# A change to a kernel

A Trainium2 kernel in raw Bass. Each change is traced through the code before it is run; then its result is given, and at the end why.

## The inputs

From the reference program:

~~~python
kernel_name = 'mk_adj_preln_d2_adj_r2_f7a256'
~~~

The reference program's inputs, by name, type and shape:

~~~text
x: float32 [4096, 512]
adj: float32 [4096, 4096]
L0_gnn_key: float32 [4096, 512]
L0_gnn_value: float32 [4096, 512]
L0_gnn_Wq: float32 [512, 512]
L0_gnn_bq: float32 [512]
L0_gnn_Wk: float32 [512, 512]
L0_gnn_bk: float32 [512]
L0_gnn_Wv: float32 [512, 512]
L0_gnn_bv: float32 [512]
L0_gnn_Wm: float32 [512, 512]
L0_gnn_bm: float32 [512]
L1_gnn_weight: float32 [512, 512]
L1_gnn_bias: float32 [512]
~~~

## The kernel

This version passes the check below. Parts that the changes do not touch are left out, as marked.

~~~python
import concourse.bass as bass
from concourse import mybir
F32 = mybir.dt.float32
F16 = mybir.dt.float16
BF16 = mybir.dt.bfloat16
I32 = mybir.dt.int32
ALU = mybir.AluOpType
ACT = mybir.ActivationFunctionType
AX_X = mybir.AxisListType.X
AX_XY = mybir.AxisListType.XY
RMAX = bass.bass_isa.ReduceOp.max
RADD = bass.bass_isa.ReduceOp.add
P = 128
N = 4096
D = 512
DB = D // P
NT = N // P
GT = 4
NG = NT // GT
# ... lines 20 to 23 left out
KB = 1024
EPS = 1e-5
NEAR_ZERO = 1e-5
MASKED = -1e9
H_SCALE = 256.0
# ... lines 29 to 32 left out
SUPPORT_SCALE = 1.0 / (H_SCALE * D)
def wait_from(eng, sem, count):
    if not isinstance(count, int) or count > 0:
        eng.wait_ge(sem, count)
class Chain:
    def __init__(self, eng, sem):
        self.eng, self.sem, self.base, self.k = eng, sem, 0, 0
    def mark(self, ins):
        self.k += 1
        return ins.then_inc(self.sem, 1)
    def settle(self):
        self.eng.wait_ge(self.sem, self.base + self.k)
    def rebase(self, base):
        self.base, self.k = base, 0
def program(nc, x, adj, key, value, wq, bq, wk, bk, wv, bv, wm, bm, w1, b1, out):
    from contextlib import ExitStack
    ctx = ExitStack()
    with ctx:
        def sb(name, shape, dt):
            return ctx.enter_context(nc.sbuf_tensor(name, shape, dt))
        def sem(name):
            return ctx.enter_context(nc.semaphore(name))
        q_scr = nc.dram_tensor("q_scr", (NT, P, 2 * DB * P), F16, kind="Internal").ap()
        w2_scr = nc.dram_tensor("w2_scr", (P, DB * 2 * D), F16, kind="Internal").ap()
        w1_scr = nc.dram_tensor("w1_scr", (P, DB * 2 * D), F16, kind="Internal").ap()
        o_scr = nc.dram_tensor("o_scr", (N, D), F32, kind="Internal").ap()
        x1_scr = nc.dram_tensor("x1_scr", (N, D), F32, kind="Internal").ap()
        KR = sb("key_region", [P, 16 * KB], F32)
        VR = sb("value_region", [P, 16 * KB], F32)
        R = sb("work_region", [P, 18 * KB], F32)
        def view(region, kb, size_kb, dt):
            w = region[:, kb * KB // 4:(kb + size_kb) * KB // 4]
            return w if dt == F32 else w.bitcast(dt)
        KT = view(KR, 0, 64, F16).rearrange("p (h a n) -> p h a n", h=2, a=DB)
        VV = view(VR, 0, 64, F16).rearrange("p (t h d) -> p t h d", h=2, d=D)
        def wview(region, kb):
            return view(region, kb, 8, F32).rearrange("p (a d) -> p a d", a=DB)
        wq_s, wk_s, wv_s, wm_s, wmT, m32 = [wview(KR, 8 * n) for n in range(6)]
# ... lines 71 to 87 stand in the diff
        pT = view(R, 56, 4, F16).rearrange("p (b t h n) -> p b t h n", b=2, t=4, h=2)
        qT = [view(R, 64 + 2 * n, 2, F16).rearrange("p (h a n) -> p h a n", h=2, a=DB) for n in range(2)]
# ... lines 90 to 100 left out
        SUP = view(KR, 0, 64, F16).rearrange("p (t h d) -> p t h d", h=2, d=D)
# ... lines 102 to 111 left out
        ident32 = sb("ident32", [P, P], F32)
# ... lines 113 to 117 left out
        kmx = sb("kmx", [P, 2, NG], F32)
        mx = sb("mx", [P, 6], F32)
        gmx = sb("gmx", [P, 6], F32)
        fl = sb("fl", [P, 8], F32)
        sc = sb("sc", [P, 16], F32)
        cq = sb("cq", [P, DB], F32)
        r_s = sb("r_s", [P, NT], F32)
# ... lines 125 to 130 stand in the diff
        linv = sb("linv", [P, 4], F32)
        miss = sb("miss", [P, NT], F32)
        miss2 = sb("miss2", [P, 2], F32)
        flag = sb("flag", [P, 1], I32)
        (G_M, G_Q, G_K, G_V, G_W2, G_W1, S_Q, S_R, G_QK, G_ALL, I_G, THR, BIG, I_O, I_S, R0) = range(16)
        def col(n):
            return sc[:, n:n + 1]
        PS = ctx.enter_context(nc.psum_tensor("ps", [P, 8, D], F32))
        def bank(n):
            return PS[:, n, :]
        def bank16(n, dt=F16):
            return PS[:, n, :].bitcast(dt).rearrange("p (t n) -> p t n", n=P)
        wqk_in, wvm_in, w1_in, bias_in = sem("wqk_in"), sem("wvm_in"), sem("w1_in"), sem("bias_in")
# ... lines 144 to 151 stand in the diff
        var_made, std_made, xn_made, h_hi, h_lo, r_made = [sem(n) for n in (
# ... lines 153 to 159 stand in the diff
        q_in = [sem(f"q_in{b}") for b in range(2)]
        scores_full, scores_scaled, hidden_found, scores_masked, max_chunk, shift_made = [sem(s) for s in (
            "scores_full", "scores_scaled", "hidden_found", "scores_masked", "max_chunk", "shift_made")]
        exp_made, p_hi, p_lo, pT_made, pT_evacuated = sem("exp_made"), sem("p_hi"), sem("p_lo"), sem("pT_made"), sem("pT_evacuated")
        context_full, context_made, context_stored, dve_att = sem("context_full"), sem("context_made"), sem("context_stored"), sem("dve_att")
        sum_made, inverse_made, abs_made = sem("sum_made"), sem("inverse_made"), sem("abs_made")
# ... lines 166 to 180 left out
        fix_loaded, fix_made, fix_stored, rounded6 = sem("fix_loaded"), sem("fix_made"), sem("fix_stored"), sem("rounded6")
        block = ctx.enter_context(nc.Block())
        def rows(t, n=1):
            return bass.ds(t * P, n * P)
        def group_rows(t, g):
# ... lines 186 to 198 stand in the diff
            step((1, 0), (0, 1))
            with eng.Fori(1, NT // 2 - 1) as j:
                step((j, 1), (j, 0))
                step((j + 1, 0), (j, 1))
# ... lines 203 to 209 stand in the diff
            def pair(j):
# ... lines 211 to 217 stand in the diff
            step(None, None, (last, 1))
        @block.sync
        def _(sp):
# ... lines 221 to 224 left out
                    sp.dma_start(bcol[:, n, :], v.rearrange("(a p) -> p a", p=P)).then_inc(bias_in, 16)
            sp.dma_start(xg[0], group_rows(x, 0)).then_inc(x_loaded[0], 16)
# ... lines 227 to 273 stand in the diff
            def attention_loads(j, b):
                t = 2 * j + b
# ... lines 276 to 278 left out
                sp.dma_start(qT[b], q_scr[bass.ds(t, 1)].rearrange("o p (h a n) -> p (o h) a n", h=2, a=DB)).then_inc(q_in[b], 16)
# ... lines 280 to 288 left out
            sp.wait_ge(context_full, NT)
            sp.wait_ge(exp_made, HC * NT)
            sp.dma_start(view(VR, 0, 8, F16), w2_scr).then_inc(proj_w_in, 16)
            sp.dma_start(view(VR, 8, 8, F16), w1_scr).then_inc(proj_w_in, 16)
            sp.dma_start(b1_b, b1.rearrange("(a d) -> a d", a=1).to_broadcast([P, D])).then_inc(proj_w_in, 16)
            sp.wait_ge(weights_stored, 32)
            sp.wait_ge(context_stored, 16 * NT)
            def projection_loads(j, b):
                g = 2 * j + b
                wait_from(sp, o_hi, g)
                wait_from(sp, o_lo, g)
                sp.dma_start(o_in, group_rows(o_scr, g)).then_inc(o_loaded, 16)
# ... lines 301 to 348 left out
        def _(pool):
# ... lines 350 to 353 left out
            for m in (ident32, ident16, identb):
                pool.affine_select(out=m[:], in_=m[:], compare_op=ALU.not_equal, fill=1.0, base=0,
# ... lines 356 to 376 stand in the diff
                    pool.wait_ge(x4_loaded[a[1]], 16 * a[0] + 16)
                    for s in range(GT):
                        pool.tensor_tensor(xs[a[1]][:, s, :], xs[a[1]][:, s, :], b2_b[:], ALU.add).then_inc(xb_made, 1)
                if g:
                    k = idx(g)
                    wait_from(pool, x1b_stored, 16 * k)
# ... lines 383 to 392 stand in the diff
        def _(pe):
            item = [0]
# ... lines 395 to 430 left out
            pe.wait_ge(weight_evacuated, item[0])
            for d in range(DB):
# ... lines 433 to 477 stand in the diff
                if g >= 2 or not isinstance(t, int) or t:
                    pe.wait_ge(pT_evacuated, TG * t + g)
# ... lines 480 to 491 left out
            def attention_step(s, c):
# ... lines 493 to 508 left out
                    p_transposes(idx(c), 0)
# ... lines 510 to 515 stand in the diff
                        last = context_products(t, g)
# ... lines 517 to 540 left out
            def projection_step(a, g, d):
# ... lines 542 to 551 left out
                if g:
# ... lines 553 to 562 stand in the diff
                if g == 0:
# ... lines 564 to 616 left out
        @block.scalar
# ... lines 618 to 675 stand in the diff
                act.copy(pT[:, g % 2], bank16(4 + g % 2).rearrange("p (t h) n -> p t h n", h=2)).then_inc(pT_evacuated, 1)
            def attention_step(s, c):
# ... lines 678 to 685 left out
                def exponentials(n):
# ... lines 687 to 691 left out
                    act.activation(p32[:, n % 2, :], tt[s[1]][:, n * SC:(n + 1) * SC], ACT.Exp,
                                   bias=nbias[:, 2:3], scale=col(I_G), accum_out=rsum[:, n:n + 1]).then_inc(exp_made, 1)
                def upper_parts(n):
                    t = idx(s)
                    if n == 0 and not c:
                        act.wait_ge(weights_stored, 32)
                    act.wait_ge(exp_made, HC * t + n + 1)
                    if c:
                        act.wait_ge(pT_made, TG * idx(c) + 2 * n + 2)
                    act.copy(phl[:, 0, n * SC:(n + 1) * SC], p32[:, n % 2, :]).then_inc(p_hi, 1)
# ... lines 702 to 726 left out
            def support_upper(g, s):
                act.wait_ge(support_full, GT * g + s + 1)
                act.activation(SUP[:, bass.ds(GT * g + s, 1), 0, :].rearrange("p t d -> p (t d)"), bank(6 + s % 2), ACT.Copy,
                               scale=SUPPORT_SCALE).then_inc(support_hi, 1)
            def projection_step(a, g, d):
# ... lines 732 to 743 left out
                if g:
                    act.wait_ge(xn4_made, GT * idx(g) + GT)
                    wait_from(act, h2T_made, GT * idx(g))
                    act.activation(h2hl[:, 0], xs[g[1]], ACT.Relu).then_inc(h2_hi, 1)
                if d:
                    for s in range(1, GT):
# ... lines 750 to 759 stand in the diff
                    act.copy(aT[:, g % 2], bank16(4 + g % 2, BF16)).then_inc(aT_evacuated, 1)
            with act.Fori(0, NT) as t:
# ... lines 762 to 769 left out
        def _(dve):
# ... lines 771 to 778 left out
            def powers_below(first, last, scales):
# ... lines 780 to 783 left out
                own.settle()
                own.mark(dve.reciprocal(gmx[:, first:last], fl[:, first:last]))
# ... lines 786 to 791 stand in the diff
            dve.wait_ge(maxima_shared, 1)
            own.mark(dve.tensor_scalar(sc[:, R0:R0 + 1], gmx[:, 0:1], float(D), gmx[:, 1:2], ALU.mult, ALU.add))
# ... lines 794 to 800 left out
            dve.tensor_copy(fl[:, 6:7], fl[:, 0:1]).then_inc(scales_made, 1)
            dve.wait_ge(weight_hi, 1)
            for a in range(DB):
# ... lines 804 to 854 stand in the diff
            dve.wait_ge(w1_in, 16)
            dve.wait_ge(wvm_in, 48)
            own.mark(dve.tensor_tensor(b2_b[:], b2_b[:], bm_b, ALU.add))
# ... lines 858 to 863 stand in the diff
            own.settle()
            own.mark(dve.tensor_scalar(col(S_R), col(G_QK), 1.0 / H_SCALE, None, ALU.mult))
# ... lines 866 to 871 left out
            own.mark(dve.tensor_scalar(col(I_O), fl[:, 3:4], TOP ** -2, fl[:, 4:5], ALU.mult, ALU.mult))
            own.mark(dve.tensor_scalar(col(I_S), fl[:, 5:6], D / TOP, None, ALU.mult))
# ... lines 874 to 893 stand in the diff
                dve.wait_ge(abs_made, HC * t + m + 1)
                dve.tensor_scalar(p32[:, m % 2, :], p32[:, m % 2, :], col(THR), col(BIG),
                                  ALU.is_lt, ALU.mult).then_inc(hidden_found, 1)
                dve.wait_ge(hidden_found, HC * t + m + 1)
                dve.tensor_tensor(wide, wide, p32[:, m % 2, :], ALU.add).then_inc(scores_masked, 1)
# ... lines 899 to 945 left out
            def projection_step(a, g, d):
# ... lines 947 to 984 left out
                if g:
                    dve.wait_ge(h2_hi, k + 1)
                    dve.scalar_tensor_tensor(h2hl[:, 1].rearrange("p s d -> p (s d)"), X.rearrange("p s d -> p (s d)"), 0.0,
                                             h2hl[:, 0].rearrange("p s d -> p (s d)"), ALU.max, ALU.subtract).then_inc(h2_lo, 1)
# ... lines 989 to 998 stand in the diff
                t = 2 * j + b
# ... lines 1000 to 1005 left out
                dve.scalar_tensor_tensor(unequal, tt[b], 0.0, a_bf[:, b, :], ALU.add, ALU.not_equal,
                                         accum_out=miss[:, bass.ds(t, 1)]).then_inc(adj_compared, 1)
# ... lines 1008 to 1061 left out
~~~

## The check

Each version is built for the chip and then run in the instruction-level simulator with its race detector on. The run must end, and the outputs must be finite and agree with the reference within bounds. A version can fail by a data race, a semaphore race, a deadlock, NaN or inf, wrong values, a read of memory that it has not written, or a refusal by the build. The simulator fills memory that was never written with NaN and refuses most reads of bytes that still belong to an earlier tile. The race detector takes semaphore waits and drains, with what follows from them, as order. Queue order serves between TensorE's matmuls and transposes, except in the row-tile case below; on another engine it does not order a compute instruction's write after an earlier compute instruction's read, whatever the distance. It also counts as data races, when nothing orders them, two engines on one PSUM bank and 32-partition quadrant, reads included; two matmuls from different row tiles of one tiling mode into one bank and quadrant; and two Pool instructions in which different Q7 cores both read or both write the same 16 partitions, the cores being counted from each operand's start partition. A wait on an engine's compute instruction covers its earlier compute instructions. Most reads of SBUF or PSUM bytes last written under another tensor's name are refused, padding included.

## Change 1, to the kernel above

~~~diff
--- before.py
+++ after.py
@@ -71,17 +71,17 @@
         bkb = view(KR, 48, 2, F32).rearrange("p (a n) -> p a n", a=DB)
         bvb = view(KR, 50, 2, F32).rearrange("p (a n) -> p a n", a=DB)
         bm_b = view(KR, 52, 2, F32)
-        w232, w1_s = wview(R, 56), wview(R, 64)
+        w232, w1_s = wview(KR, 54), wview(KR, 24)
         key32 = view(VR, 0, 64, F32).rearrange("p (t d) -> p t d", d=D)
-        junk = view(KR, 40, 4, BF16).rearrange("p (s d) -> p s d", s=GT)
+        junk = view(R, 60, 4, BF16).rearrange("p (s d) -> p s d", s=GT)
         xg = [view(R, 8 * n, 8, F32).rearrange("p (s d) -> p s d", s=GT) for n in range(2)]
-        hT = view(R, 16, 8, F16).rearrange("p (h a n) -> p h a n", h=2, a=DB)
+        hT = [view(r, kb, 8, F16).rearrange("p (h a n) -> p h a n", h=2, a=DB) for r, kb in ((KR, 0), (R, 16))]
         mhl = view(R, 24, 8, F16).rearrange("p (a h d) -> p a h d", a=DB, h=2)
         qst = view(R, 32, 8, F16).rearrange("p (s h a n) -> p s h a n", s=GT, h=2, a=DB)
         q32 = view(R, 40, 4, F32).rearrange("p (b n) -> p b n", b=2)
         u_b = view(R, 44, 2, F32)
-        value_in = [view(R, kb, 8, F32).rearrange("p (s d) -> p s d", s=GT) for kb in (48, 32)]
-        whl = view(R, 40, 8, F16).rearrange("p (a h d) -> p a h d", a=DB, h=2)
+        value_in = [view(R, kb, 8, F32).rearrange("p (s d) -> p s d", s=GT) for kb in (48, 56, 32, 40)]
+        w2hl, w1hl = [view(R, kb, 8, F16).rearrange("p (a h d) -> p a h d", a=DB, h=2) for kb in (56, 64)]
         tt = [view(R, 16 * n, 16, F32) for n in range(2)]
         phl = view(R, 32, 16, F16).rearrange("p (h m) -> p h m", h=2)
         p32 = view(R, 48, 8, F32).rearrange("p (b m) -> p b m", b=2)
@@ -125,6 +125,7 @@
         stats = sb("stats", [P, GT, 6], F32)
         mv = sb("mv", [P, GT, 2], F32)
         rs = sb("rs", [P, GT], F32)
+        mean_rs = sb("mean_rs", [P, GT], F32)
         rsum = sb("rsum", [P, HC], F32)
         rmax = sb("rmax", [P, HC], F32)
         nbias = sb("nbias", [P, 4], F32)
@@ -144,8 +145,8 @@
         ident_zero, ident_made, cols_spread = sem("ident_zero"), sem("ident_made"), sem("cols_spread")
         weight_product, weight_evacuated = sem("weight_product"), sem("weight_evacuated")
         maxima_made, maxima_shared, dve_own, scales_made = sem("maxima_made"), sem("maxima_shared"), sem("dve_own"), sem("scales_made")
-        weight_hi, weight_scaled, weight_lo, weights_stored = [sem(n) for n in (
-            "weight_hi", "weight_scaled", "weight_lo", "weights_stored")]
+        weight_hi, weight_lo, weights_stored, rs_made = [sem(n) for n in (
+            "weight_hi", "weight_lo", "weights_stored", "rs_made")]
         x_loaded = [sem(f"x_loaded{b}") for b in range(2)]
         key_loaded = [sem(f"key_loaded{b}") for b in range(2)]
         vscan_in, key_scanned, value_scanned = sem("vscan_in"), sem("key_scanned"), sem("value_scanned")
@@ -153,7 +154,7 @@
             "var_made", "std_made", "xn_made", "h_hi", "h_lo", "r_made")]
         hT_made, q_product, q32_made, q_hi, q_lo, q_stored = [sem(n) for n in (
             "hT_made", "q_product", "q32_made", "q_hi", "q_lo", "q_stored")]
-        value_loaded = [sem(f"value_loaded{b}") for b in range(2)]
+        value_loaded = [sem(f"value_loaded{b}") for b in range(4)]
         keyT_made, key_hi, key_lo, value_hi, value_lo = [sem(n) for n in (
             "keyT_made", "key_hi", "key_lo", "value_hi", "value_lo")]
         adj_in = [sem(f"adj_in{b}") for b in range(2)]
@@ -186,13 +187,17 @@
             return t[bass.ds(g * (GT * P), GT * P), :].rearrange("(s p) d -> p s d", p=P)
         def idx(tile):
             return 2 * tile[0] + tile[1]
-        def query_steps(eng, step):
-            step((0, 0), None)
-            step((0, 1), (0, 0))
-            with eng.Fori(1, NG // 2) as j:
-                step((j, 0), (j - 1, 1))
-                step((j, 1), (j, 0))
-            step(None, (NG // 2 - 1, 1))
+        def split_keys_and_values(keys, values, between=None):
+            keys(0)
+            values(0)
+            if between:
+                between()
+            for g in range(1, NG):
+                keys(g)
+                if g % 2 == 0:
+                    values(g // 2)
+            for g in range(NG // 2, NG):
+                values(g)
         def attention_steps(eng, step):
             step((0, 0), None)
             step((0, 1), (0, 0))
@@ -203,7 +208,7 @@
             last = NT // 2 - 1
             step((last, 1), (last, 0))
             step(None, (last, 1))
-        def projection_steps(step):
+        def group_steps(step):
             step((0, 0), None, None)
             step((0, 1), (0, 0), None)
             step((1, 0), (0, 1), (0, 0))
@@ -211,7 +216,7 @@
                 step((j, 1), (j, 0), (j - 1, 1))
                 step((j + 1, 0), (j, 1), (j, 0))
             return pair
-        def projection_end(step):
+        def group_end(step):
             last = NG // 2 - 1
             step((last, 1), (last, 0), (last - 1, 1))
             step(None, (last, 1), (last, 0))
@@ -227,47 +232,61 @@
             sp.dma_start(wm_s, wm.rearrange("(a p) d -> p a d", p=P)).then_inc(wvm_in, 16)
             sp.dma_start(wv_s, wv.rearrange("(a p) d -> p a d", p=P)).then_inc(wvm_in, 16)
             sp.dma_start(bm_b, bm.rearrange("(a d) -> a d", a=1).to_broadcast([P, D])).then_inc(wvm_in, 16)
+            def group_loads(k, b):
+                if not isinstance(k, int) or k >= 2:
+                    sp.wait_ge(hT_made, GT * (k - 1))
+                    sp.wait_ge(r_made, k - 1)
+                if not isinstance(k, int) or k:
+                    sp.dma_start(xg[b], group_rows(x, k)).then_inc(x_loaded[b], 16)
+                if not isinstance(k, int) or k >= 2:
+                    sp.wait_ge(key_scanned, k - 1)
+                sp.dma_start(key32[:, bass.ds(k * GT, GT), :], group_rows(key, k)).then_inc(key_loaded[b], 16)
+                wait_from(sp, value_scanned, k)
+                sp.dma_start(value_in[0], group_rows(value, k)).then_inc(vscan_in, 16)
+            def store_queries(k):
+                sp.wait_ge(q_hi, DB * (k + 1))
+                sp.wait_ge(q_lo, DB * (k + 1))
+                sp.dma_start(q_scr[bass.ds(k * GT, GT)].rearrange("s p m -> p s m"),
+                             qst.rearrange("p s h a n -> p s (h a n)")).then_inc(q_stored, 16)
+            group_loads(0, 0)
+            group_loads(1, 1)
+            sp.wait_ge(weight_product, 2 * DB + 2)
             sp.dma_start(w1_s, w1.rearrange("(a p) d -> p a d", p=P)).then_inc(w1_in, 16)
-            def first_loads(g, before):
-                if g:
-                    k, b = idx(g), g[1]
-                    if before and (not isinstance(k, int) or k >= 2):
-                        sp.wait_ge(hT_made, GT * (k - 1))
-                        sp.wait_ge(r_made, k - 1)
-                    if not isinstance(k, int) or k:
-                        sp.dma_start(xg[b], group_rows(x, k)).then_inc(x_loaded[b], 16)
-                    if not isinstance(k, int) or k >= 2:
-                        sp.wait_ge(key_scanned, k - 1)
-                    sp.dma_start(key32[:, bass.ds(k * GT, GT), :], group_rows(key, k)).then_inc(key_loaded[b], 16)
-                    wait_from(sp, value_scanned, k)
-                    sp.dma_start(value_in[0], group_rows(value, k)).then_inc(vscan_in, 16)
-                if before:
-                    k = idx(before)
-                    sp.wait_ge(q_hi, DB * (k + 1))
-                    sp.wait_ge(q_lo, DB * (k + 1))
-                    sp.dma_start(q_scr[bass.ds(k * GT, GT)].rearrange("s p m -> p s m"),
-                                 view(R, 32, 8, F16).rearrange("p (s m) -> p s m", s=GT)).then_inc(q_stored, 16)
-            query_steps(sp, first_loads)
+            group_loads(2, 0)
+            with sp.Fori(1, NG // 2 - 1) as j:
+                group_loads(2 * j + 1, 1)
+                store_queries(2 * j - 2)
+                group_loads(2 * j + 2, 0)
+                store_queries(2 * j - 1)
+            group_loads(NG - 1, 1)
+            store_queries(NG - 4)
+            store_queries(NG - 3)
+            def load_values(g):
+                sp.dma_start(value_in[g % 4], group_rows(value, g)).then_inc(value_loaded[g % 4], 16)
             sp.wait_ge(value_scanned, NG)
-            sp.dma_start(value_in[0], group_rows(value, 0)).then_inc(value_loaded[0], 16)
-            sp.wait_ge(q_stored, 16 * NG)
-            sp.dma_start(value_in[1], group_rows(value, 1)).then_inc(value_loaded[1], 16)
-            with sp.Fori(1, NG // 2) as j:
-                for b in range(2):
-                    sp.wait_ge(value_hi, 2 * j + b - 1)
-                    sp.wait_ge(value_lo, 2 * j + b - 1)
-                    sp.dma_start(value_in[b], group_rows(value, 2 * j + b)).then_inc(value_loaded[b], 16)
-            for n, home in enumerate((w2_scr, w1_scr)):
+            load_values(0)
+            store_queries(NG - 2)
+            for n, (home, staged) in enumerate(((w2_scr, w2hl), (w1_scr, w1hl))):
                 sp.wait_ge(weight_hi, n + 2)
                 sp.wait_ge(weight_lo, n + 2)
-                sp.dma_start(home, view(R, 40, 8, F16)).then_inc(weights_stored, 16)
+                sp.dma_start(home, staged.rearrange("p a h d -> p (a h d)")).then_inc(weights_stored, 16)
+            sp.wait_ge(weights_stored, 16)
+            load_values(1)
             sp.wait_ge(hT_made, NG * GT)
             sp.wait_ge(r_made, NG)
             sp.dma_start(tt[0], adj[rows(0), :]).then_inc(adj_in[0], 16)
+            store_queries(NG - 1)
+            sp.wait_ge(q_stored, 16 * NG)
+            sp.wait_ge(weights_stored, 32)
+            sp.dma_start(qT[0], q_scr[0].rearrange("p (h a n) -> p h a n", h=2, a=DB)).then_inc(q_in[0], 16)
+            for g in range(2, NG):
+                if g >= 4:
+                    sp.wait_ge(value_hi, g - 3)
+                    sp.wait_ge(value_lo, g - 3)
+                load_values(g)
             sp.wait_ge(q_product, NG * DB)
             sp.dma_start(tt[1], adj[rows(1), :]).then_inc(adj_in[1], 16)
-            for b in range(2):
-                sp.dma_start(qT[b], q_scr[b].rearrange("p (h a n) -> p h a n", h=2, a=DB)).then_inc(q_in[b], 16)
+            sp.dma_start(qT[1], q_scr[1].rearrange("p (h a n) -> p h a n", h=2, a=DB)).then_inc(q_in[1], 16)
             def store_context(t):
                 sp.wait_ge(context_made, t + 1)
                 sp.dma_start(o_scr[rows(t), :], o32).then_inc(context_stored, 16)
@@ -356,21 +375,19 @@
                                    pattern=[[-1, P]], channel_multiplier=1).then_inc(ident_made, 1)
             pool.wait_ge(maxima_made, 1)
             pool.partition_all_reduce(gmx[:, 0:2], mx[:, 0:2], P, RMAX).then_inc(maxima_shared, 1)
-            def query_step(g, before):
-                if before:
+            def query_step(a, g, d):
+                if d and not a and g:
+                    pool.wait_ge(maxima_made, 2)
+                    pool.partition_all_reduce(gmx[:, 2:6], mx[:, 2:6], P, RMAX).then_inc(maxima_shared, 1)
+                if d:
                     for o in range(DB):
-                        pool.wait_ge(q_hi, DB * idx(before) + o + 1)
+                        pool.wait_ge(q_hi, DB * idx(d) + o + 1)
                         pool.tensor_tensor(qst[:, :, 1, o, :], q32[:, o % 2, :].rearrange("p (s n) -> p s n", s=GT),
                                            qst[:, :, 0, o, :], ALU.subtract).then_inc(q_lo, 1)
-            query_steps(pool, query_step)
-            pool.wait_ge(maxima_made, 2)
-            pool.partition_all_reduce(gmx[:, 2:6], mx[:, 2:6], P, RMAX).then_inc(maxima_shared, 1)
-            pool.wait_ge(scales_made, 2)
-            for n, (w, g) in enumerate(((w232, G_W2), (w1_s, G_W1))):
-                pool.wait_ge(weight_hi, n + 2)
-                pool.tensor_scalar(w, w, col(g), None, ALU.mult).then_inc(weight_scaled, 1)
-                pool.wait_ge(weight_scaled, n + 1)
-                pool.tensor_tensor(whl[:, :, 1, :], w, whl[:, :, 0, :], ALU.subtract).then_inc(weight_lo, 1)
+            pair = group_steps(query_step)
+            with pool.Fori(1, NG // 2 - 1) as j:
+                pair(j)
+            group_end(query_step)
             pool.wait_ge(proj_w_in, 48)
             def projection_step(a, g, d):
                 if a:
@@ -383,10 +400,10 @@
                     for s in range(GT):
                         pool.wait_ge(x1_made, GT * k + s + 1)
                         pool.tensor_tensor(x1b[:, s, :], xs[g[1]][:, s, :], b1_b, ALU.add).then_inc(x1b_made, 1)
-            pair = projection_steps(projection_step)
+            pair = group_steps(projection_step)
             with pool.Fori(1, NG // 2 - 1) as j:
                 pair(j)
-            projection_end(projection_step)
+            group_end(projection_step)
             pool.wait_ge(misses_summed, 1)
             pool.partition_all_reduce(miss2[:, 1:2], miss2[:, 0:1], P, RADD).then_inc(misses_shared, 1)
         @block.tensor
@@ -433,45 +450,63 @@
                 weight_item(product(lambda a: wv_s[:, a, d * P:(d + 1) * P], lambda a: wmT[:, a, :]))
             weight_item(product(lambda a: bvb[:, a, :], lambda a: wmT[:, a, :]))
             pe.wait_ge(weight_evacuated, item[0])
-            def query_step(g, before):
-                if before:
-                    k = idx(before)
-                    pe.wait_ge(h_hi, GT * (k + 1))
-                    pe.wait_ge(h_lo, GT * (k + 1))
-                    if isinstance(k, int) and k == 0:
-                        pe.wait_ge(weight_hi, 1)
-                        pe.wait_ge(weight_lo, 1)
-                    for o in range(DB):
-                        if not isinstance(k, int) or k:
-                            pe.wait_ge(q32_made, DB * k + o - 3)
-                        n = 0
-                        for lh, rh in ((0, 0), (0, 1), (1, 0)):
-                            for a in range(DB):
-                                last = pe.matmul(bank(4 + o), mhl[:, a, lh, o * P:(o + 1) * P], hT[:, rh, a, :],
-                                                 start=(n == 0), stop=(n == 3 * DB - 1))
-                                n += 1
-                        last.then_inc(q_product, 1)
-                if g:
-                    k = idx(g)
-                    for s in range(GT):
-                        pe.wait_ge(xn_made, GT * k + s + 1)
+            def query_products(d):
+                k = idx(d)
+                pe.wait_ge(h_hi, GT * (k + 1))
+                pe.wait_ge(h_lo, GT * (k + 1))
+                if isinstance(k, int) and k == 0:
+                    pe.wait_ge(weight_hi, 1)
+                    pe.wait_ge(weight_lo, 1)
+                for o in range(DB):
+                    if not isinstance(k, int) or k:
+                        pe.wait_ge(q32_made, DB * k + o - 3)
+                    n = 0
+                    for lh, rh in ((0, 0), (0, 1), (1, 0)):
                         for a in range(DB):
-                            last = pe.transpose(bank(s)[:, a * P:(a + 1) * P], xg[g[1]][:, s, a * P:(a + 1) * P], ident32[:])
-                        last.then_inc(hT_made, 1)
-            query_steps(pe, query_step)
+                            last = pe.matmul(bank(4 + o), mhl[:, a, lh, o * P:(o + 1) * P], hT[d[1]][:, rh, a, :],
+                                             start=(n == 0), stop=(n == 3 * DB - 1))
+                            n += 1
+                    last.then_inc(q_product, 1)
+            def turn_x(g):
+                k = idx(g)
+                if not isinstance(k, int) or k:
+                    pe.wait_ge(h_hi, GT * k)
+                    pe.wait_ge(h_lo, GT * k)
+                for s in range(GT):
+                    pe.wait_ge(xn_made, GT * k + s + 1)
+                    for a in range(DB):
+                        last = pe.transpose(bank(s)[:, a * P:(a + 1) * P], xg[g[1]][:, s, a * P:(a + 1) * P], ident32[:])
+                    last.then_inc(hT_made, 1)
+            def query_step(a, g, d):
+                if g:
+                    turn_x(g)
+                if d:
+                    query_products(d)
+            pair = group_steps(query_step)
+            with pe.Fori(1, NG // 2 - 1) as j:
+                pair(j)
+            last_pair = NG // 2 - 1
+            query_step((last_pair, 1), (last_pair, 0), (last_pair - 1, 1))
+            query_step(None, (last_pair, 1), (last_pair, 0))
+            def turn_keys(g):
+                for s in range(GT):
+                    t = GT * g + s
+                    if g >= 2:
+                        pe.wait_ge(key_hi, t - 7)
+                        pe.wait_ge(key_lo, t - 7)
+                    for a in range(DB):
+                        last = pe.transpose(bank(t % 8)[:, a * P:(a + 1) * P], key32[:, t, a * P:(a + 1) * P], ident32[:])
+                    last.then_inc(keyT_made, 1)
             pe.wait_ge(key_scanned, NG)
+            pe.wait_ge(h_hi, NG * GT)
+            pe.wait_ge(h_lo, NG * GT)
+            turn_keys(0)
+            query_products((last_pair, 1))
             pe.wait_ge(q32_made, NG * DB)
-            for t in range(NT):
-                if t >= 8:
-                    pe.wait_ge(key_hi, t - 7)
-                    pe.wait_ge(key_lo, t - 7)
-                for a in range(DB):
-                    last = pe.transpose(bank(t % 8)[:, a * P:(a + 1) * P], key32[:, t, a * P:(a + 1) * P], ident32[:])
-                last.then_inc(keyT_made, 1)
+            for g in range(1, NG):
+                turn_keys(g)
             pe.wait_ge(key_hi, NT)
             pe.wait_ge(key_lo, NT)
-            pe.wait_ge(value_hi, NG)
-            pe.wait_ge(value_lo, NG)
             def p_transposes(t, g):
                 pe.wait_ge(p_hi, HC * t + g // 2 + 1)
                 pe.wait_ge(p_lo, HC * t + g // 2 + 1)
@@ -510,6 +545,9 @@
                 if c:
                     t = idx(c)
                     wait_from(pe, context_made, t)
+                    if isinstance(t, int) and t == 0:
+                        pe.wait_ge(value_hi, NG)
+                        pe.wait_ge(value_lo, NG)
                     for g in range(TG):
                         if g + 1 < TG:
                             p_transposes(t, g + 1)
@@ -553,10 +591,10 @@
                     pe.wait_ge(h2_hi, idx(g) + 1)
                     pe.wait_ge(h2_lo, idx(g) + 1)
                     turn_group(2, h2hl, idx(g), h2T_evacuated, h2T_made)
-            pair = projection_steps(projection_step)
+            pair = group_steps(projection_step)
             with pe.Fori(1, NG // 2 - 1) as j:
                 pair(j)
-            projection_end(projection_step)
+            group_end(projection_step)
             pe.wait_ge(support_hi, NT)
             pe.wait_ge(support_lo, NT)
             def adj_transposes(t, b, g):
@@ -618,58 +656,79 @@
         def _(act):
             homes = [m32[:, d, :] for d in range(DB)] + [u_b, cs[:]] + [wmT[:, a, :] for a in range(DB)] \
                 + [w232[:, d, :] for d in range(DB)] + [b2_b[:]]
+            def root(a):
+                act.wait_ge(var_made, idx(a) + 1)
+                act.activation(rs[:], mv[:, :, 1], ACT.Sqrt).then_inc(std_made, 1)
+            def normalise(a):
+                act.wait_ge(rs_made, idx(a) + 1)
+                for s in range(GT):
+                    act.activation(xg[a[1]][:, s, :], xg[a[1]][:, s, :], ACT.Identity, bias=mean_rs[:, s:s + 1],
+                                   scale=rs[:, s:s + 1]).then_inc(xn_made, 1)
+            early = {1: (0, 0), 3 * DB: (0, 1)}
             for n, home in enumerate(homes):
+                if n in early:
+                    root(early[n])
+                    normalise(early[n])
                 act.wait_ge(weight_product, n + 1)
                 act.copy(home, bank(n % 8)[:, 0:home.shape[1]]).then_inc(weight_evacuated, 1)
-            act.wait_ge(scales_made, 1)
-            act.wait_ge(weight_evacuated, len(homes))
-            act.activation(mhl[:, :, 0, :], m32, ACT.Copy, scale=col(G_M)).then_inc(weight_hi, 1)
-            def query_step(g, before):
-                def query(o):
-                    k = idx(before)
-                    act.wait_ge(q_product, DB * k + o + 1)
-                    if o >= 2 or not isinstance(k, int) or k:
-                        act.wait_ge(q_hi, DB * k + o - 1)
-                        act.wait_ge(q_lo, DB * k + o - 1)
-                    act.activation(q32[:, o % 2, :], bank(4 + o), ACT.Identity, bias=cq[:, o:o + 1],
-                                   scale=col(S_Q)).then_inc(q32_made, 1)
-                    act.wait_ge(q32_made, DB * k + o + 1)
-                    if o == 0:
-                        wait_from(act, q_stored, 16 * k)
-                    act.copy(qst[:, :, 0, o, :], q32[:, o % 2, :].rearrange("p (s n) -> p s n", s=GT)).then_inc(q_hi, 1)
-                if before:
-                    query(0)
-                if g:
-                    act.wait_ge(var_made, idx(g) + 1)
-                    act.activation(rs[:], mv[:, :, 1], ACT.Sqrt).then_inc(std_made, 1)
-                if before:
-                    for o in range(1, DB):
-                        query(o)
-                if g:
-                    for s in range(GT):
-                        act.wait_ge(hT_made, GT * idx(g) + s + 1)
-                        act.activation(hT[:, 0, :, s * P:(s + 1) * P], bank(s).rearrange("p (a n) -> p a n", a=DB),
-                                       ACT.Relu).then_inc(h_hi, 1)
-            query_steps(act, query_step)
+                if n == 2 * DB + 1:
+                    act.wait_ge(scales_made, 1)
+                    act.wait_ge(weight_evacuated, n + 1)
+                    act.activation(mhl[:, :, 0, :], m32, ACT.Copy, scale=col(G_M)).then_inc(weight_hi, 1)
+            def upper_h(g):
+                for s in range(GT):
+                    act.wait_ge(hT_made, GT * idx(g) + s + 1)
+                    act.activation(hT[g[1]][:, 0, :, s * P:(s + 1) * P], bank(s).rearrange("p (a n) -> p a n", a=DB),
+                                   ACT.Relu).then_inc(h_hi, 1)
+            def query(d, o):
+                k = idx(d)
+                act.wait_ge(q_product, DB * k + o + 1)
+                if o >= 2 or not isinstance(k, int) or k:
+                    act.wait_ge(q_hi, DB * k + o - 1)
+                    act.wait_ge(q_lo, DB * k + o - 1)
+                act.activation(q32[:, o % 2, :], bank(4 + o), ACT.Identity, bias=cq[:, o:o + 1],
+                               scale=col(S_Q)).then_inc(q32_made, 1)
+                act.wait_ge(q32_made, DB * k + o + 1)
+                if o == 0:
+                    wait_from(act, q_stored, 16 * k)
+                act.copy(qst[:, :, 0, o, :], q32[:, o % 2, :].rearrange("p (s n) -> p s n", s=GT)).then_inc(q_hi, 1)
+            def ahead_in_loop(a):
+                return not isinstance(a[0], int) or a[0] > 0
+            def query_step(a, g, d):
+                if g:
+                    upper_h(g)
+                if d:
+                    query(d, 0)
+                if a and ahead_in_loop(a):
+                    root(a)
+                if d:
+                    query(d, 1)
+                if a and ahead_in_loop(a):
+                    normalise(a)
+                if d:
+                    query(d, 2)
+                    query(d, 3)
+            pair = group_steps(query_step)
+            with act.Fori(1, NG // 2 - 1) as j:
+                pair(j)
+            last_pair = NG // 2 - 1
+            query_step((last_pair, 1), (last_pair, 0), (last_pair - 1, 1))
+            query_step(None, (last_pair, 1), (last_pair, 0))
             act.wait_ge(scales_made, 2)
-            act.wait_ge(q_lo, NG * DB)
-            act.wait_ge(r_made, NG)
-            def split_upper(j):
-                for b in range(2):
-                    g = 2 * j + b
-                    for s in range(GT):
-                        t = GT * g + s
-                        act.wait_ge(keyT_made, t + 1)
-                        act.activation(KT[:, 0, :, bass.ds(t * P, P)], bank(GT * b + s).rearrange("p (a n) -> p a n", a=DB),
-                                       ACT.Copy, scale=col(G_K)).then_inc(key_hi, 1)
-                    act.wait_ge(value_loaded[b], 16 * j + 16)
-                    act.activation(VV[:, bass.ds(g * GT, GT), 0, :], value_in[b], ACT.Copy, scale=col(G_V)).then_inc(value_hi, 1)
-            split_upper(0)
-            act.activation(whl[:, :, 0, :], w232, ACT.Copy, scale=col(G_W2)).then_inc(weight_hi, 1)
-            with act.Fori(1, NG // 2) as j:
-                split_upper(j)
-            act.wait_ge(weights_stored, 16)
-            act.activation(whl[:, :, 0, :], w1_s, ACT.Copy, scale=col(G_W1)).then_inc(weight_hi, 1)
+            for w, g, staged in ((w232, G_W2, w2hl), (w1_s, G_W1, w1hl)):
+                act.activation(staged[:, :, 0, :], w, ACT.Copy, scale=col(g)).then_inc(weight_hi, 1)
+            def upper_keys(g):
+                for t in range(GT * g, GT * g + GT):
+                    act.wait_ge(keyT_made, t + 1)
+                    act.activation(KT[:, 0, :, t * P:(t + 1) * P], bank(t % 8).rearrange("p (a n) -> p a n", a=DB),
+                                   ACT.Copy, scale=col(G_K)).then_inc(key_hi, 1)
+            def upper_values(g):
+                act.wait_ge(value_loaded[g % 4], 16 * (g // 4) + 16)
+                act.activation(VV[:, g * GT:(g + 1) * GT, 0, :], value_in[g % 4], ACT.Copy, scale=col(G_V)).then_inc(value_hi, 1)
+            act.wait_ge(weight_hi, 3)
+            act.wait_ge(weight_lo, 3)
+            act.wait_ge(q_product, DB * (NG - 1))
+            split_keys_and_values(upper_keys, upper_values, lambda: [query((last_pair, 1), o) for o in range(DB)])
             act.wait_ge(value_lo, NG)
             def take_pT(t, g):
                 act.wait_ge(pT_made, TG * t + g + 1)
@@ -750,10 +809,10 @@
                         support_upper(idx(d), s)
                 if g:
                     take_turned(h2T, idx(g), 2, h2T_made, h2T_evacuated)
-            pair = projection_steps(projection_step)
+            pair = group_steps(projection_step)
             with act.Fori(1, NG // 2 - 1) as j:
                 pair(j)
-            projection_end(projection_step)
+            group_end(projection_step)
             def take_aT(t):
                 for g in range(4):
                     act.wait_ge(aT_made, 4 * t + g + 1)
@@ -786,6 +845,51 @@
                 own.settle()
                 own.mark(dve.tensor_scalar(sc[:, scales:scales + last - first], gmx[:, first:last], TOP, None, ALU.mult))
                 own.settle()
+            PER2 = 5
+            def layernorm(a, base):
+                X = xg[a[1]]
+                own.rebase(base + PER2 * idx(a))
+                dve.wait_ge(x_loaded[a[1]], 16 * a[0] + 16)
+                for s in range(GT):
+                    last = dve.bn_stats(stats[:, s, :], X[:, s, :])
+                own.mark(last)
+                own.settle()
+                own.mark(dve.memset(nbias[:, 0:1], 0.0))
+                for s in range(GT):
+                    last = dve.bn_aggr(mv[:, s, :], stats[:, s, :])
+                own.mark(last)
+                own.settle()
+                dve.tensor_scalar(mv[:, :, 1], mv[:, :, 1], EPS, None, ALU.add).then_inc(var_made, 1)
+            def norm_scales(a):
+                dve.wait_ge(std_made, idx(a) + 1)
+                own.mark(dve.reciprocal(rs[:], rs[:]))
+                own.settle()
+                own.mark(dve.tensor_scalar(rs[:], rs[:], H_SCALE, None, ALU.mult))
+                own.settle()
+                dve.scalar_tensor_tensor(mean_rs[:], mv[:, :, 0], -1.0, rs[:], ALU.mult, ALU.mult).then_inc(rs_made, 1)
+            def scans(a):
+                k = idx(a)
+                dve.wait_ge(key_loaded[a[1]], 16 * a[0] + 16)
+                dve.tensor_reduce(kmx[:, 0, bass.ds(k, 1)], key32[:, bass.ds(k * GT, GT), :], AX_XY, ALU.max,
+                                  apply_absolute_value=True).then_inc(key_scanned, 1)
+                dve.wait_ge(vscan_in, 16 * k + 16)
+                dve.tensor_reduce(kmx[:, 1, bass.ds(k, 1)], value_in[0], AX_XY, ALU.max,
+                                  apply_absolute_value=True).then_inc(value_scanned, 1)
+            def row_terms(g):
+                k = idx(g)
+                dve.wait_ge(xn_made, GT * k + GT)
+                for s in range(GT):
+                    last = dve.scalar_tensor_tensor(junk[:, s, :], xg[g[1]][:, s, :], 0.0, u_b, ALU.max, ALU.mult,
+                                                    accum_out=r_s[:, bass.ds(k * GT + s, 1)])
+                last.then_inc(r_made, 1)
+            def lower_h(g):
+                for s in range(GT):
+                    dve.wait_ge(h_hi, GT * idx(g) + s + 1)
+                    dve.scalar_tensor_tensor(hT[g[1]][:, 1, :, s * P:(s + 1) * P], bank(s).rearrange("p (a n) -> p a n", a=DB), 0.0,
+                                             hT[g[1]][:, 0, :, s * P:(s + 1) * P], ALU.max, ALU.subtract).then_inc(h_lo, 1)
+            layernorm((0, 0), own.base + own.k)
+            norm_scales((0, 0))
+            scans((0, 0))
             dve.wait_ge(weight_evacuated, DB + 2)
             own.mark(dve.tensor_reduce(mx[:, 0:1], m32, AX_XY, ALU.max, apply_absolute_value=True))
             dve.tensor_reduce(mx[:, 1:2], cs[:, 0:DB], AX_X, ALU.max, apply_absolute_value=True).then_inc(maxima_made, 1)
@@ -804,51 +908,31 @@
                 last = dve.scalar_tensor_tensor(mhl[:, a, 1, :], m32[:, a, :], col(G_M), mhl[:, a, 0, :], ALU.mult, ALU.subtract)
             last.then_inc(weight_lo, 1)
             dve.wait_ge(weight_lo, 1)
-            BASE2 = own.base + own.k
-            PER2 = 5
-            def query_step(g, before):
-                if not g:
-                    return
-                k, b = idx(g), g[1]
-                X = xg[b]
-                own.rebase(BASE2 + PER2 * k)
-                dve.wait_ge(x_loaded[b], 16 * g[0] + 16)
-                for s in range(GT):
-                    last = dve.bn_stats(stats[:, s, :], X[:, s, :])
-                own.mark(last)
-                dve.wait_ge(key_loaded[b], 16 * g[0] + 16)
-                own.settle()
-                dve.tensor_reduce(kmx[:, 0, bass.ds(k, 1)], key32[:, bass.ds(k * GT, GT), :], AX_XY, ALU.max,
-                                  apply_absolute_value=True).then_inc(key_scanned, 1)
-                for s in range(GT):
-                    last = dve.bn_aggr(mv[:, s, :], stats[:, s, :])
-                own.mark(last)
-                own.settle()
-                dve.tensor_scalar(mv[:, :, 1], mv[:, :, 1], EPS, None, ALU.add).then_inc(var_made, 1)
-                dve.wait_ge(vscan_in, 16 * k + 16)
-                dve.tensor_reduce(kmx[:, 1, bass.ds(k, 1)], value_in[0], AX_XY, ALU.max,
-                                  apply_absolute_value=True).then_inc(value_scanned, 1)
-                dve.wait_ge(std_made, k + 1)
-                own.mark(dve.reciprocal(rs[:], rs[:]))
-                own.settle()
-                own.mark(dve.tensor_scalar(rs[:], rs[:], H_SCALE, None, ALU.mult))
-                own.settle()
-                for s in range(GT):
-                    dve.tensor_scalar(X[:, s, :], X[:, s, :], mv[:, s, 0:1], rs[:, s:s + 1],
-                                      ALU.subtract, ALU.mult).then_inc(xn_made, 1)
-                dve.wait_ge(xn_made, GT * k + GT)
-                for s in range(GT):
-                    last = dve.scalar_tensor_tensor(junk[:, s, :], X[:, s, :], 0.0, u_b, ALU.max, ALU.mult,
-                                                    accum_out=r_s[:, bass.ds(k * GT + s, 1)])
-                last.then_inc(r_made, 1)
-                for s in range(GT):
-                    dve.wait_ge(h_hi, GT * k + s + 1)
-                    dve.scalar_tensor_tensor(hT[:, 1, :, s * P:(s + 1) * P], bank(s).rearrange("p (a n) -> p a n", a=DB), 0.0,
-                                             hT[:, 0, :, s * P:(s + 1) * P], ALU.max, ALU.subtract).then_inc(h_lo, 1)
-                own.mark(dve.memset(rs[:, 0:1], 0.0))
-                assert own.k == PER2
-            query_steps(dve, query_step)
+            BASE2 = own.base + own.k - PER2
+            dve.wait_ge(weight_evacuated, DB + 1)
+            def query_step(a, g, d):
+                if g:
+                    row_terms(g)
+                if a:
+                    layernorm(a, BASE2)
+                if g:
+                    lower_h(g)
+                if a:
+                    norm_scales(a)
+                    scans(a)
+            row_terms((0, 0))
+            layernorm((0, 1), BASE2)
+            norm_scales((0, 1))
+            lower_h((0, 0))
+            scans((0, 1))
+            query_step((1, 0), (0, 1), (0, 0))
+            with dve.Fori(1, NG // 2 - 1) as j:
+                query_step((j, 1), (j, 0), (j - 1, 1))
+                query_step((j + 1, 0), (j, 1), (j, 0))
+            last_pair = NG // 2 - 1
+            query_step((last_pair, 1), (last_pair, 0), (last_pair - 1, 1))
             own.rebase(BASE2 + PER2 * NG)
+            row_terms((last_pair, 1))
             dve.wait_ge(key_scanned, NG)
             dve.wait_ge(value_scanned, NG)
             dve.wait_ge(weight_evacuated, 15)
@@ -858,6 +942,7 @@
             for n, w in ((4, w232), (5, w1_s)):
                 own.mark(dve.tensor_reduce(mx[:, n:n + 1], w, AX_XY, ALU.max, apply_absolute_value=True))
             dve.tensor_reduce(mx[:, 2:4], kmx[:], AX_X, ALU.max).then_inc(maxima_made, 1)
+            lower_h((last_pair, 1))
             dve.wait_ge(maxima_shared, 2)
             powers_below(2, 6, G_K)
             own.mark(dve.tensor_scalar(col(G_QK), col(G_Q), col(G_K), None, ALU.mult))
@@ -874,20 +959,20 @@
             own.settle()
             dve.wait_ge(r_made, NG)
             dve.tensor_scalar(r_s[:], r_s[:], col(S_R), col(R0), ALU.mult, ALU.add).then_inc(scales_made, 1)
-            def split_lower(j):
-                for b in range(2):
-                    g = 2 * j + b
-                    for s in range(GT):
-                        t = GT * g + s
-                        dve.wait_ge(key_hi, t + 1)
-                        dve.scalar_tensor_tensor(KT[:, 1, :, bass.ds(t * P, P)], bank(GT * b + s).rearrange("p (a n) -> p a n", a=DB),
-                                                 col(G_K), KT[:, 0, :, bass.ds(t * P, P)], ALU.mult, ALU.subtract).then_inc(key_lo, 1)
-                    dve.wait_ge(value_hi, g + 1)
-                    dve.scalar_tensor_tensor(VV[:, bass.ds(g * GT, GT), 1, :], value_in[b], col(G_V),
-                                             VV[:, bass.ds(g * GT, GT), 0, :], ALU.mult, ALU.subtract).then_inc(value_lo, 1)
             dve.wait_ge(scales_made, 2)
-            with dve.Fori(0, NG // 2) as j:
-                split_lower(j)
+            for n, (w, g, staged) in enumerate(((w232, G_W2, w2hl), (w1_s, G_W1, w1hl))):
+                dve.wait_ge(weight_hi, n + 2)
+                dve.scalar_tensor_tensor(staged[:, :, 1, :], w, col(g), staged[:, :, 0, :], ALU.mult, ALU.subtract).then_inc(weight_lo, 1)
+            def lower_keys(g):
+                for t in range(GT * g, GT * g + GT):
+                    dve.wait_ge(key_hi, t + 1)
+                    dve.scalar_tensor_tensor(KT[:, 1, :, t * P:(t + 1) * P], bank(t % 8).rearrange("p (a n) -> p a n", a=DB),
+                                             col(G_K), KT[:, 0, :, t * P:(t + 1) * P], ALU.mult, ALU.subtract).then_inc(key_lo, 1)
+            def lower_values(g):
+                dve.wait_ge(value_hi, g + 1)
+                dve.scalar_tensor_tensor(VV[:, g * GT:(g + 1) * GT, 1, :], value_in[g % 4], col(G_V),
+                                         VV[:, g * GT:(g + 1) * GT, 0, :], ALU.mult, ALU.subtract).then_inc(value_lo, 1)
+            split_keys_and_values(lower_keys, lower_values)
             att = Chain(dve, dve_att)
             def mask_chunk(t, T, m):
                 wide = T[:, m * SC:(m + 1) * SC]
@@ -989,10 +1074,10 @@
                 if d:
                     for s in range(2, GT):
                         support_lower(idx(d), s)
-            pair = projection_steps(projection_step)
+            pair = group_steps(projection_step)
             with dve.Fori(1, NG // 2 - 1) as j:
                 pair(j)
-            projection_end(projection_step)
+            group_end(projection_step)
             dve.wait_ge(x1b_stored, 16 * NG)
             dve.wait_ge(pT_evacuated, TG * NT)
             def conv_step(j, b):
~~~

### Trace

1. The hunks in order.
- Views: `w232` moves to KR 54..62 KB, `w1_s` to KR 24..32 (the home of `wm_s`), `junk` to R 60..64. `hT` becomes two buffers: KR 0..8 (`wq_s`) and R 16..24. `value_in` has four slots: R 48, 56, 32, 40. `w2hl`/`w1hl` sit at R 56 and 64.
- `mean_rs` and `rs_made` are new; `weight_scaled` goes; `value_loaded` has four semaphores.
- `split_keys_and_values` replaces the split loops; `projection_steps` is renamed `group_steps`.
- SP: new load, store and prefetch order. Pool: the second all-reduce moves and the weight lows leave.
- PE: transposes run one group ahead; keys 0 precede the last queries.
- ACT: normalisation moves here. DVE: `layernorm`, `norm_scales`, `scans`, `row_terms`, `lower_h` are split out.

2. Views. KR: wq 0, wk 8, wv 16, wm 24, wmT 32, m32 40..48, bkb 48..50, bvb 50..52, bm_b 52..54, w232 54..62. `w1_s` over `wm_s`: SP waits `weight_product >= 2*DB+2` = 10. The ACT homes are m32 (4), u_b, cs, wmT (4), so products 1..10 include the wm transposes. Products 11..15 use wv_s, wmT, bvb. So wm_s is dead at 10, provided wm serves only wmT; PE completes in order. This closes. `hT[0]` at KR 0..8 over wq_s: the first write by ACT's `upper_h((0,0))` follows all homes; PE's wait on `weight_evacuated` 15 precedes `turn_x`. wq's products are over. This closes too.

3. Different names in one region: KR, VR and R are single tensors with views, so no read crosses a tensor name.

4. R occupancy in the query phase: xg 0..16, hT[1] 16..24, mhl 24..32, qst 32..40, q32 40..44, u_b 44..46, value_in[0] 48..56, junk 60..64, and w2hl 56..64, w1hl 64..72. qT occupies 64..68. Is junk against w2hl ordered? junk is last written by DVE `row_terms(last)`, which increments r_made; `dve.wait_ge(r_made, NG)` comes before scales_made 2, and ACT waits `scales_made, 2` before writing w2hl. This closes. Lines 90 to 100 are not shown; they may hold later-phase views.

5. SP loads. NG = 8. `group_loads(0,0)`: x 0 was loaded earlier; key 0, vscan 0. `group_loads(1,1)`: x, key, then value_scanned>=1, value 1. DVE `scans((0,0))` comes after `norm_scales((0,0))`, which needs ACT `root((0,0))` at n=1. ACT n=0 needs weight product 1, from PE, needing wqk only. ACT n=1: root waits var_made 1 from DVE layernorm (x 0), normalise waits rs_made 1. DVE supplies these before its scans. No cycle. SP then waits weight_product 10: PE products 9 and 10 need evacuation for bank reuse (8 banks), fed by ACT. wvm_in was issued before. Fine.
`group_loads(2,0)`: waits hT_made 4 and r_made 1, key_scanned 1, value_scanned 2. hT_made 4 needs PE past all 15 products. Products 12..15 give w232 and need w2's operands wv and wm; no w1. ACT n=12: root((0,1)) needs var_made 2: DVE reaches `layernorm((0,1))` after mhl low, `weight_evacuated` DB+1, and row_terms((0,0)).

6. DVE early order: layernorm, norm_scales, scans, then waits weight_evacuated 6, increments maxima_made, waits maxima_shared (Pool), increments scales_made to 1, waits `weight_hi,1`. ACT's weight_hi 1 is at n = 9, after copying item 10. `dve.wait_ge(weight_evacuated, DB+1)` for u_b = 5. row_terms waits xn_made 4, done. layernorm((0,1)), then norm_scales waits std_made 2, from ACT at n=12 root. ACT gets products 11, 12 from PE. `lower_h((0,0))` waits h_hi 1, which needs ACT after homes. scans((0,1)) follows. No cycle: ACT's homes need only rs_made 2, which precedes lower_h.
x 1 load lands in `group_loads(1,1)` before the value wait. Good.

7. Shared single-buffered `rs`, `mv`, `stats`, `mean_rs`. DVE writes rs (reciprocal) after std_made. ACT root(a) writes rs after var_made a+1; its earlier readers are ACT normalise(a-1) itself and DVE. Write after earlier ACT read on the same engine, with queue order not serving: root(a) waits var_made(a+1), incremented by DVE's tensor_scalar. Does DVE's layernorm(a) follow xn_made for a-1? The order is row_terms(g), which waits xn_made GT*k+GT of g = a-1, then layernorm(a). So normalise(a-1) has completed before var_made. This closes mean_rs and rs too; DVE's norm_scales final read of rs (rs_made a) precedes ACT's normalise, closing also.
mv: DVE bn_aggr(a) writes mv after ACT's root(a-1) read: xn_made implies it. DVE's own read of mv by the mean_rs instruction: rs_made increments, ACT waited, xn_made returns. Closed. stats: bn_stats(a) after bn_aggr(a-1) read it, same engine: bn_aggr mark was settled. Closed.

8. In layernorm, `own.mark(last)` of bn_stats, settle, memset nbias, bn_aggr mark, settle: marks 3; norm_scales marks 2. PER2 = 5 agrees. The memset nbias repeats: WAW each group, ordered by the settle. For (0,0), base is `own.base + own.k`; layernorm rebases to base + 0. After 5 marks, own.k = 5 at that base, then maxima marks follow. BASE2 = own.base+own.k-5, so layernorm((0,1)) rebases to BASE2+5 = the current count. Right. Final rebase BASE2+40 with NG = 8: eight groups times five, right. In the loop the rebase uses register expressions.
The tensor_scalar on mv reads and writes mv after settle. rs_made carries no own mark, but nothing on DVE needs it.

9. xg in-place by ACT: written by DMA, x_loaded waited by DVE, var_made gives ACT order. xg reload waits hT_made GT*(k-1) and r_made k-1: group k-2's transposes and row terms. k=2: 4 and 1. Right; ACT's normalise precedes.

10. PE order in the pipeline: step(a,g,d): turn_x(g), then query_products(d). turn_x(k) waits h_hi and h_lo 4k: banks 0..3 evacuated for k-1. query_products(d=k-1) uses hT[d[1]]. ACT `upper_h(g)` writes hT[g[1]], last read by PE's query products of g-2. Is that ordered? ACT upper_h(g) waits hT_made GT*g+s+1; the PE transpose of g follows query_products(g-2) in PE's queue (step n: turn_x(g), products(g-1); the previous step held products(g-2)). hT_made on PE covers earlier PE instructions. Closed. DVE lower_h waits h_hi; closed.

11. Deadlock in steady state. ACT step(a,g,d): upper_h(g), query(d,0), root(a), query(d,1), normalise(a), query(d,2),(d,3). DVE step: row_terms(g), layernorm(a), lower_h(g), norm_scales(a), scans(a). PE: turn_x(g), products(d). ACT step 3 is a=(1,0), g=(0,1), d=(0,0). The first `step((0,0),None,None)` on ACT does nothing; the second does upper_h((0,0)); the third runs upper_h(1), query(0,0), root(2). DVE: query_step((1,0),(0,1),(0,0)): row_terms(1) needs xn_made 8 from ACT's early normalise. layernorm(2) needs x_loaded[0] 32: SP needs hT_made 4, r_made 1; then var_made 3, lower_h(1), norm_scales(2) waits root. ACT root waits var_made 3, after upper_h(1), which needs hT_made of group 1, needing h_lo 4 (lower_h(0), already issued). query(0,0) needs q_product 1: PE products(0) after turn_x(1). Banks 4..7 wait nothing. Fine. query(d,2) waits q_lo from Pool, which runs its queries independently.
Does SP block? Loads for group 3 `group_loads(3,1)`: hT_made 8, r_made 2, key_scanned 2, value_scanned 3; scans(2) follow norm_scales(2). Then store_queries(0): q_hi 4, q_lo 4. ACT queries of d=0 happen in step 3. Then group_loads(4,0): hT_made 12, r_made 3, value_scanned 4. hT_made 12 needs turn_x(2), needing xn_made 12 and h_lo 8. ACT query(1,0) needs q_stored 16, stored by SP before group_loads(4)? DVE step 4: a=3, x 3 loaded before the store. ACT step 4: upper_h(2), query(1,0): o==0 waits q_stored 16*1, from store_queries(0), which follows group_loads(3) in full, with value_scanned 3 = scans(2), in DVE step 3. Closed. store_queries(1) after group_loads(4), whose value_scanned 4 is scans(3), DVE step 4, needing ACT's step-4 normalise(3), needing query(1,0),(1,1). Then ACT step 5: upper_h(3), query(2,0) waits q_stored 32: store(1) after group_loads(4). No cycle; the margin holds each trip.

12. Loop counts: SP j=1..2: loads 3,4,5,6 and stores 0..3. Then group_loads(7), store 4, store 5. Pool: group_steps gives the first three steps, then the pairs, so `d and not a and g` holds only for step(None,(last,1),(last,0)); the condition is static. Pool waits maxima_made 2, before doing queries 6. DVE's maxima_made 2 comes after row_terms(7), key_scanned, value_scanned 8, weight_evacuated 15, w1_in. value_scanned 8 needs scans(7), in DVE's last step, needing ACT's normalise(7) in step a=7, d=5: queries 5. ACT query(5,2) needs Pool's q_lo of d=5, done earlier in step a=7. Good. vscan 7 load: group_loads(7) precedes stores 4 and 5; it needs value_scanned 7 = scans(6), step a=6, whose ACT queries 4 need q_stored 64, i.e. stores 0..3, before group_loads(7). Good. ACT step a=7: query(5,0) waits q_stored 80: store 4 after group_loads(7), which needs hT_made 24, r_made 6, value_scanned 7. Good.

13. Pool's end: `group_end` calls step((3,1),(3,0),(2,1)), step(None,(3,1),(3,0)), and group_end's printed body in its last line is `step(None, None, (last, 1))`, so Pool handles d=7. PE and ACT write the ends by hand and do d=7 later. d=7 in PE: `query_products((last_pair,1))` after turn_keys(0).

14. PE tail: key_scanned 8, h_hi/h_lo 32, turn_keys(0) on banks 0..3; products(7) on banks 4..7 wait q32_made; then q32_made 32, turn_keys(1) uses banks 4..7, for g>=2 waits key_hi t-7. DVE's lower_h(7) runs after maxima_made 2. ACT's last step has upper_h(7), query(6). Closed.

15. ACT tail: scales_made 2, then weight_hi 2 and 3 writing w2hl at R 56..64, w1hl 64..72. It waits weight_hi 3, weight_lo 3, q_product 28, then keys(0) write KT 0..64 of KR. KT's plane 0 for group 0 covers KR 0..32 strided by a (each a block 4096*2 B = 8 KB), and plane 1 32..64. Overlaps: hT[0] at KR 0..8, w1_s 24..32, w232 54..62, m32 40..48. q_product 28 covers the reads of hT[0] by group 6; weight_lo 3 covers DVE's reads of w232, w1_s and m32; group 7 reads hT[1] in R. `bm_b` is consumed on DVE before scales_made 2. Closed.

16. The new prefetches. Slot 0 (R 48..56) waits value_scanned 8. Slot 1 is R 56..64, the bytes of w2hl, so it must follow the w2 store's read. SP issues
`sp.dma_start(home, staged...).then_inc(weights_stored, 16)` for w2, then, after `weight_hi` and `weight_lo` 3, the same for w1, and only then `sp.wait_ge(weights_stored, 16)`, then `load_values(1)`.
Question: does 16 mean that the w2 store is done? Nothing waits on the first store before the second is issued. The removed ACT line `act.wait_ge(weights_stored, 16)` used to hold back the second weight_hi, hence the second store; it is gone and DVE makes weight_lo 3 from scales_made and weight_hi alone. Both stores may be in flight with 32 increments pending. The Trainium skill's DMA page states that completion is not FIFO per issuing engine, and that two DMAs in flight sharing one semaphore can fill each other's count. So 16 can be met in part by w1's increments, with w2hl still being read. This is a wait that different increments can meet, and load_values(1) then overwrites w2hl.

17. Other shared counts. q_stored: store k needs q_hi of k, and ACT's first q_hi of k waits `16 * k`, so only one is in flight. value_loaded: slot g % 4 reloads after value_hi and value_lo g-3, so each prior load has landed. weights_stored 32 before qT[0] (over w1hl) is the full sum. Slots 2 and 3 (over qst, q32, u_b) follow `q_stored` 128, by which q_lo and r_made are complete.

18. Weighing: early order, chain counts, buffers and banks close. The one fault is the partial wait of 16 with two stores outstanding on `weights_stored`. It is met at the wait itself; the race detector should therefore name the semaphore first. The forecast is a semaphore race, with a data race on R 56..64 as the alternative report.

Verdict before the run: it fails with a semaphore race (chance of passing: 12 in 100).

### Result

The version failed with a semaphore race.

~~~text
SemaphoreRace: SP (I-180) waits for semaphore $115 weights_stored >= 16, which can be met by SP (I-175) (incremented it to 16) and also by SP (I-178) (incremented it to 32): on hardware the wait may pass after either.
~~~

## Trying a fix

Step 16 found this: I-175 is the `w2_scr` store from `w2hl`, I-178 the `w1_scr` store from `w1hl`, and I-180 the wait for 16 on `weights_stored`. Only 32 shows that both stores have ended; the wait before `load_values(1)` must therefore ask for 32.

~~~diff
--- before.py
+++ after.py
@@ -271,5 +271,5 @@
                 sp.wait_ge(weight_lo, n + 2)
                 sp.dma_start(home, staged.rearrange("p a h d -> p (a h d)")).then_inc(weights_stored, 16)
-            sp.wait_ge(weights_stored, 16)
+            sp.wait_ge(weights_stored, 32)
             load_values(1)
             sp.wait_ge(hT_made, NG * GT)
~~~

The two stores add exactly 32, so no part of that sum can stand for the whole, and `w2hl` is read before slot 1 is loaded. Both stores are already issued at the wait, so it adds no cycle. The other waits on this semaphore already ask for 32. What remains is a later race in the reordered query, key or value phases that the first fault hid, or a conflict in the left-out lines. Chance of passing: 85 in 100.

The patched version passed the check.

The patched version passed, which confirms that a wait for 32 removes the ambiguity; it was not run on a chip. It cures the fault with more order than needed: `load_values(1)`, which reuses only the bytes of `w2hl`, now also waits for the `w1hl` store, so their overlap is given up. The first try's "must therefore ask for 32" is too strong: `sp.wait_ge(weights_stored, 16)` between the two stores would also separate the counts, though no run tested that.

## Why change 1 failed

The rule is that of the message and of the Trainium skill's DMA page: two DMAs in flight on one semaphore can fill each other's count. In the passing kernel, ACT's `act.wait_ge(weights_stored, 16)` held back the third `weight_hi`, and so the second store, until the first had ended.

On a chip the wait can pass early, by that page. Within one ring, the value load's write comes after an earlier store packet's read.

The trace in hindsight. Step 16 decided it, by finding the removed ACT wait and the two pending stores; the message confirms both possible increments. Step 5 is false: "products 12..15 give w232". By `homes`, with DB = 4, products 1..4 are m32, 5 is u_b, 6 is cs, 7..10 are wmT, 11..14 are w232 and 15 is b2_b. The slip changes no wait count.

Steps 11 and 12 are false where they say that `scans(3)` and `scans(7)` need ACT's `normalise` of the same group. On DVE `scans(a)` follows `norm_scales(a)`, which waits for `std_made`, so it needs `root(a)`, which ACT runs after `query(d, 0)` and before `query(d, 1)`. The real dependence is weaker than the one traced, so the finding of no cycle stands.

In step 16 the "second weight_hi" that the removed wait held back is the third by count. Step 2's closing of `w1_s` over `wm_s` rested on left-out lines ("provided wm serves only wmT"). Step 18's alternative, a data race on R 56..64, was not what the message reported.

To carry over. When a change removes a wait that kept two DMAs on one semaphore apart, check each remaining wait for a partial count: if both can be in flight, a wait for 16 does not show that either one has ended, since the 16 may be a mix of increments from both.
